# A change to a kernel

A Trainium2 kernel in raw Bass. Each change is traced through the code before it is run; then its result is given, and at the end why.

## The inputs

From the reference program:

~~~python
kernel_name = 'mk_adaln_ffn_d2_seqx_r4_87d449'
~~~

The reference program's inputs, by name, type and shape:

~~~text
x: float32 [64, 64, 1024]
cond_128: float32 [64, 128]
fside_S_0: float32 [64]
L0_cond_weight: float32 [64, 16, 9]
L0_cond_c_weight: float32 [64, 128]
L0_ffn_weight: float32 [1024, 1024]
L1_cond_W0: float32 [128, 128]
L1_cond_b0: float32 [128]
L1_cond_W1: float32 [128, 128]
L1_cond_b1: float32 [128]
L1_cond_W2: float32 [128, 8]
L1_cond_b2: float32 [8]
L1_cond_weight: float32 [8, 64, 64, 1]
L1_cond_bias_k: float32 [8, 64]
L1_ffn_W: float32 [1024, 1024]
L1_ffn_b: float32 [1024]
L1_ffn_A: float32 [1024, 32]
L1_ffn_Bmat: float32 [32, 1024]
L1_ffn_LiMEs: float32 [8, 32]
~~~

## The kernel

This version passes the check below. Parts that the changes do not touch are left out, as marked.

~~~python
from contextlib import ExitStack
import numpy as np
import concourse.bass as bass
from concourse import mybir
F32 = mybir.dt.float32
F16 = mybir.dt.float16
BF16 = mybir.dt.bfloat16
U32 = mybir.dt.uint32
I32 = mybir.dt.int32
ALU = mybir.AluOpType
ACT = mybir.ActivationFunctionType
AX = mybir.AxisListType
P = 128
B, CH, L = 64, 64, 1024
GRP, CG = 4, 16
TAPS = 9
PH = 8
MB = L // PH
MW = MB + 1
NT = B // 2
NL = L // P
HALF = L // 2
NK, HID = 8, 128
R, E = 32, 8
ZR = R + E
NTOK = B * CH
NANCH = NTOK // 2
NJ = NANCH // P
ZW = 64 + ZR
QMAX = 127.0
MAGIC = 12582912.0
EXPMASK = 0x7F800000
TOP = 13
RING = 6
KEPT = NT - RING
ORDER = tuple(range(KEPT, NT)) + tuple(range(KEPT))
NXB = 10
W_ABS, W_BOUND, W_SPLIT = 3, 11, 13
PACK = {}
PACK_W = 0
# ... lines 41 to 45 left out
def program(nc, x, x_phases, conv_taps, pack, w_nat, w_rows, w_q, mix_w, w_b, b_ffn, out):
    ctx = ExitStack()
    with ctx:
        ctx.enter_context(nc.allow_non_contiguous_dma(reason="small weights"))
        def sb(name, shape, dt):
            return ctx.enter_context(nc.sbuf_tensor(name, shape, dt))
        sems = {}
        def sem(name):
            if name not in sems:
                sems[name] = ctx.enter_context(nc.semaphore(name))
            return sems[name]
        def wait(eng, name, val):
            if val > 0:
                eng.wait_ge(sem(name), val)
# ... lines 60 to 84 left out
        b_rank = row_bias[0:R, :]
        ident = sb("ident", [P, P], F32)
        identb = sb("identb", [P, P], BF16)
        ones16 = sb("ones16", [P, 1], F16)
# ... lines 89 to 116 left out
        w_sum = sb("w_sum", [P, NL], F32)
        w_max = sb("w_max", [P, 1], F32)
        w_top = sb("w_top", [1, 1], F32)
        w_exp = sb("w_exp", [P, 1], F32)
        w_up = sb("w_up", [P, 1], F32)
# ... lines 122 to 150 left out
        ps = ctx.enter_context(nc.psum_tensor("ps", [P, 8 * 512], F32))
        def bank(n, k=1):
            return ps[:, n * 512:(n + k) * 512]
        ps_conv, ps_mix, ps_tr, ps_small, ps_dense = bank(0, 2), bank(2, 2), bank(4), bank(5), bank(6, 2)
        ps_trb = ps_tr.bitcast(BF16)
        ps_g = bank(2, 4)
        agg_dram = nc.dram_tensor("agg_scratch", [2, B, CH, 32], F32, kind="Internal").ap()
        aggb_dram = nc.dram_tensor("aggb_scratch", [B * CH], F32, kind="Internal").ap()
        x1_dram = nc.dram_tensor("x1_scratch", [NT, P, L], F32, kind="Internal").ap()
        x2_dram = nc.dram_tensor("x2_scratch", [KEPT, P, L], F32, kind="Internal").ap()
        def acc_bank(t, h):
            return bank(h) if t else bank(2 + h)
        def dense_bank(n, h):
            return bank(6 + h) if n % 2 == 0 else bank(h)
        def delta_bank(n, h):
            return bank(2 + 2 * (n % 2) + h)
        def x2_slot(n):
            return (KEPT + n) % RING
        def xb(n):
            s = n % NXB
            if s < 3:
                return x_ph[:, s, 0:L]
            return x_in[:, s - 3, :] if s < 6 else mix_late[:, s - 6, :]
# ... lines 174 to 177 left out
        def _(sp):
            def load_wq(o):
                sp.dma_start(wq_nat[:, o * L:(o + 1) * L], w_q[o * P:(o + 1) * P, :]).then_inc(sem(f"wq_loaded{o}"), 16)
            def load_phases(t):
                wait(sp, "conv_ready", t - 2)
                sp.dma_start(x_ph[:, t % 3, :], x_phases[t]).then_inc(sem(f"ph_loaded{t % 3}"), 16)
            def load_x(t):
                wait(sp, "x1_ready", 2 * (t - 2))
                sp.dma_start(x_in[:, t % 3, :], x_t[t]).then_inc(sem(f"x_loaded{t % 3}"), 16)
# ... lines 187 to 217 left out
            sp.wait_ge(sem("agg_b_saved"), 16)
            sp.dma_start(zT[64:ZW, :], aggb_dram.rearrange("(a n) -> a n", a=1).to_broadcast([ZR, NTOK])).then_inc(sem("z_bias_loaded"), 16)
            sp.dma_start(mixb_col[:, :], aggb_dram.rearrange("(t p) -> p t", p=P)).then_inc(sem("mixb_col_loaded"), 16)
            def save_x1(t):
                wait(sp, "x1_ready", 2 * t + 2)
                sp.dma_start(x1_dram[t], x1[:, t % 2, :]).then_inc(sem(f"x1_saved{t % 2}"), 16)
            def save_x2(t):
                wait(sp, "lo_ready", 2 * t + 2)
                sp.dma_start(x2_dram[t], ring[:, t % RING, :]).then_inc(sem(f"x2_moved{t % RING}"), 16)
            def load_w(j):
                if 2 <= j < NL + 2:
                    sp.wait_ge(sem("w_abs_ready"), j - 1)
                    sp.wait_ge(sem("w_sum_ready"), j - 1)
                elif j >= NL + 2:
                    sp.wait_ge(sem("w_lo_ready"), j - 1 - NL)
                k = j % NL
                sp.dma_start(wst[:, j % 2, :], (w_nat if j < NL else w_rows)[k * P:(k + 1) * P, :]).then_inc(sem(f"w_loaded{j % 2}"), 16)
# ... lines 235 to 246 left out
            def fetch_x2(n):
                t = ORDER[n]
                sp.wait_ge(sem("dense_ready"), 2 * (n - RING) + 2)
                sp.wait_ge(sem(f"x2_moved{t % RING}"), 16 * (t // RING + 1))
                sp.dma_start(ring[:, x2_slot(n), :], x2_dram[t]).then_inc(sem(f"x2_moved{x2_slot(n)}"), 16)
            load_phases(3)
            load_x(2)
            for c in range(1, NT + 2):
# ... lines 255 to 266 left out
                if c == 2:
                    sp.dma_start(bias_b[:, :], b_ffn.rearrange("(a l) -> a l", a=1).to_broadcast([P, L])).then_inc(sem("bias_loaded"), 16)
                if c == NT:
                    for n in range(3):
# ... lines 271 to 278 left out
        def _(pe):
            mm, tr = nc.tensor.matmul, nc.tensor.transpose
            def wq_transposed(o, h):
                pe.wait_ge(sem("wq_rounded"), o + 1)
                if o >= 1:
                    pe.wait_ge(sem("wqT_ready"), 2 * o - 1 + h)
                q = wq_nat[:, o * L:(o + 1) * L].rearrange("p (m e) -> p e m", e=PH)
                for p in range(4):
                    last = tr(bank(6 + h)[:, p * P:(p + 1) * P], q[:, 4 * h + p, :], ident[:, :])
                last.then_inc(sem("wqT_psum"), 1)
            def wq_scales_out(h):
                pe.wait_ge(sem("wq_rounded"), 4 * h + 4)
                pe.wait_ge(sem("agg_ready"), 4)
                if h == 0:
                    pe.wait_ge(sem("agg_b_ready"), 1)
                for o in range(4 * h, 4 * h + 4):
                    last = mm(ps_mix[:, o * P:(o + 1) * P], wq_scale[:, o:o + 1].to_broadcast([P, P]), ident[:, :], start=True, stop=True)
                last.then_inc(sem("wsc_psum"), 1)
            def agg_weights(j):
                if j >= 2:
                    pe.wait_ge(sem("agg_ready"), j - 1)
                else:
                    pe.wait_ge(sem("attT_ready"), 1)
                    pe.wait_ge(sem("kw_loaded"), 16)
                for h in range(2):
                    o = 32 * h + 8 * j
                    last = mm(bank(3 + j % 2)[h * B:(h + 1) * B, :], attT[:, :], kw[:, o * CH:(o + 8) * CH], start=True, stop=True)
                last.then_inc(sem("agg_psum"), 1)
            def conv(t):
# ... lines 308 to 310 left out
                for g in range(GRP):
                    if g % 2 == 0 and t > 2:
                        wait(pe, "f_ready", 2 * t - 3 + g // 2)
                    o = ps_conv[:, g * 2 * MB:(g + 1) * 2 * MB]
                    mm(o, conv_w[:, g, P:2 * P], xp[:, g, :, 0:MB], start=True, stop=False)
                    last = mm(o, conv_w[:, g, 0:P], xp[:, g, :, 1:MW], start=False, stop=True)
                last.then_inc(sem("conv_ready"), 1)
            def z_done(c):
                return max(2 * ((c - 2) // 2), 0)
            def row_total(t):
                wait(pe, "x1sum_ready", t + 1)
                wait(pe, "yinv_ready", min(t + 2, NT))
                top = x1sum[:, t % 2:t % 2 + 1].bitcast(BF16)[:, 1:2]
                mm(ps_small[:, 140:141], ones_b[:, :], top, start=True, stop=True).then_inc(sem("total_psum"), 1)
            def tokens_out(t):
                wait(pe, "yq_ready", t + 1)
                wait(pe, "yqT_ready", t)
                wait(pe, "z_ready", z_done(t + 1))
                if t == 0:
                    pe.wait_ge(sem("agg_ready"), 4)
                for s in range(8):
                    last = tr(ps_trb[:, s * P:(s + 1) * P], yq[:, s, :], identb[:, :])
                last.then_inc(sem("yqT_psum"), 1)
            def mix(t, h):
                if t == 0 and h == 0:
                    pe.wait_ge(sem("mixT_loaded"), 64)
                wait(pe, "x1_ready", 2 * t + 2)
                wait(pe, "lo_ready", 2 * t - 1 + h)
                for k in range(4):
                    ck = 4 * h + k
                    last = mm(ps_mix[:, ck * P:(ck + 1) * P], x1[:, t % 2, ck * P:(ck + 1) * P], mixT[:, t, :], start=True, stop=True)
                last.then_inc(sem("mix_ready"), 1)
            def int_product(t, h, lo=0, hi=PH):
                if lo == 0:
                    wait(pe, "yqT_ready", t + 1)
                    wait(pe, "f_ready", 2 * t - 1 + h)
                    if t == 0:
                        pe.wait_ge(sem("wqT_ready"), 8 * h + 8)
                        pe.wait_ge(sem("wsc_ready"), h + 1)
                    else:
                        wait(pe, "yb_ready", min(t + 2, NT))
                for p in range(lo, hi):
                    last = mm(acc_bank(t, h), yqT[:, p, :], wqT[:, p, h * HALF:(h + 1) * HALF], start=p == 0, stop=p == PH - 1)
                if hi == PH:
                    last.then_inc(sem("acc_ready"), 1)
            def max_rows(t):
                wait(pe, "rowmax_ready", t + 1)
                wait(pe, "bound_ready", 2 * (t - 2) + 1)
                tr(ps_small[0:8, 0:P], rowmax[:, :], ident[:, :]).then_inc(sem("rowmaxT_ready"), 1)
            def max_back(t):
                wait(pe, "chanmax_ready", t + 1)
                tr(ps_small[:, 128:136], chanmax_rep[:, :, :].rearrange("p a c -> p (a c)"), ident[0:8, 0:8]).then_inc(sem("max_psum"), 1)
            def z_bias_sums():
                pe.wait_ge(sem("z_w_ready"), 1)
                for n, c in ((0, 0), (1, 64)):
                    for k in range(NL):
                        last = mm(bank(6)[64:ZW, 0:1], z_w[:, k, c:c + ZR], ones16[:, 0:1],
                                  start=n == 0 and k == 0, stop=n == 1 and k == NL - 1)
                last.then_inc(sem("z_col_psum"), 1)
            def rank_pair(t):
                wait(pe, "lo_ready", 2 * t + 4)
                wait(pe, "z_ready", t)
                wait(pe, "yqT_ready", min(t + 3, NT))
                if t == 0:
                    pe.wait_ge(sem("z_w_ready"), 1)
                s = t % RING
                for k in range(NL):
                    mm(ps_tr[0:ZW, 0:2 * P], z_w[:, k, :], x2_cols[:, s:s + 2, 0, k, :], start=k == 0, stop=False, skip_group_check=True)
                for k in range(NL):
                    last = mm(ps_tr[0:ZR, 0:2 * P], z_w[:, k, 0:ZR], x2_cols[:, s:s + 2, 1, k, :],
                              start=False, stop=k == NL - 1, skip_group_check=True)
                last.then_inc(sem("z_psum"), 1)
            anchors = zT.rearrange("p (j a e) -> p j a e", a=P, e=2)
            def logits_out(j):
                wait(pe, "z_ready", 2 * j + 2)
                if j == 0:
                    pe.wait_ge(sem("gate_w_ready"), 1)
                    pe.wait_ge(sem("limesT_ready"), 1)
                o = 256 + j * 2 * E
                return mm(ps_small[:, o:o + 2 * E], anchors[0:ZR, j, :, 1], gate_w[:, :], start=True, stop=True)
            def dense(n, h, lo=0, hi=NL):
                if lo == 0:
                    if n == 0 and h == 0:
                        pe.wait_ge(sem("w_lo_ready"), NL)
                        pe.wait_ge(sem("wsum_ready"), 1)
                    if n == 1:
                        pe.wait_ge(sem("f_ready"), 2 * NT)
                    if n < RING:
                        pe.wait_ge(sem("lo_ready"), 2 * (KEPT + n) + 2)
                    else:
                        pe.wait_ge(sem(f"x2_moved{x2_slot(n)}"), 16 * (len(range(x2_slot(n), KEPT, RING)) + n // RING))
                    wait(pe, "folded", 2 * n - 3 + h)
                o = dense_bank(n, h)
                for k in range(lo, hi):
                    for i, (a, w) in enumerate(((0, 0), (0, 1), (1, 0))):
                        last = mm(o, x2_cols[:, x2_slot(n), a, k, :], ffn_wT[:, w, k, h * HALF:(h + 1) * HALF],
                                  start=k == 0 and i == 0, stop=k == NL - 1 and i == 2)
                if hi == NL:
                    last.then_inc(sem("dense_ready"), 1)
            def warm(n):
                for _ in range(n):
                    mm(bank(3)[:, 0:P], identb[:, :], identb[:, :], start=True, stop=True)
            pe.wait_ge(sem("ident_ready"), 2)
            warm(24)
            pe.wait_ge(sem("pack1_loaded"), 16)
            for g in range(GRP):
                last = mm(ps_small[:, 128 + g * B:128 + (g + 1) * B], pk[:, PACK["w_ctx"]][:, g * P:(g + 1) * P],
                          pk[:, PACK["condT"]], start=True, stop=True)
            last.then_inc(sem("ctx_psum"), 1)
            mm(bank(2)[:, 0:B], pk[:, PACK["mw0"]], pk[:, PACK["condT"]], start=True, stop=True).then_inc(sem("mlp_psum"), 1)
            pe.wait_ge(sem("h_act"), 1)
            mm(bank(2)[:, 64:64 + B], pk[:, PACK["mw1"]], h0[:, :], start=True, stop=True).then_inc(sem("mlp_psum"), 1)
            pe.wait_ge(sem("h_act"), 2)
            mm(bank(2)[0:B, 128:128 + NK], h1[:, :], pk[:, PACK["mw2"]], start=True, stop=True).then_inc(sem("mlp_psum"), 1)
            pe.wait_ge(sem("conv_w_loaded"), 16)
            conv(0)
            wq_transposed(0, 0)
            wq_transposed(0, 1)
            pe.wait_ge(sem("att_ready"), 1)
            tr(bank(2)[0:NK, 192:192 + B], att[:, :], ident[0:B, 0:B]).then_inc(sem("mlp_psum"), 1)
            wq_transposed(1, 0)
            wq_transposed(1, 1)
            warm(16)
            max_rows(0)
            conv(1)
            max_back(0)
            agg_weights(0)
            agg_weights(1)
            wq_transposed(2, 0)
            wq_transposed(2, 1)
            pe.wait_ge(sem("pack2_loaded"), 16)
            mm(bank(2)[0:B, 256:256 + CH], attT[:, :], pk[0:NK, PACK["mixb"]], start=True, stop=True).then_inc(sem("agg_b_psum"), 1)
            tr(bank(2)[0:R, 384:384 + E], pk[0:E, PACK["limes"]], ident[0:E, 0:E]).then_inc(sem("limesT_psum"), 1)
            agg_weights(2)
            agg_weights(3)
            wq_transposed(3, 0)
            wq_transposed(3, 1)
            wq_transposed(4, 0)
            wq_transposed(4, 1)
            max_rows(1)
            tokens_out(0)
            wq_scales_out(0)
            max_back(1)
            wq_transposed(5, 0)
            wq_transposed(5, 1)
            wq_transposed(6, 0)
            wq_transposed(6, 1)
            int_product(0, 0)
            wq_transposed(7, 0)
            wq_transposed(7, 1)
            wq_scales_out(1)
            conv(2)
            int_product(0, 1)
            pe.wait_ge(sem("s_max_ready"), 5)
            pe.wait_ge(sem("yinv_ready"), 2)
            tr(ps_small[0:5, 160:288], s_max[:, :], ident[:, :]).then_inc(sem("s_top_psum"), 1)
            logits_at = {c: [] for c in range(W_BOUND + 1, NT)}
            j = 0
            for c in logits_at:
                while 2 * j + 2 <= z_done(c - 1) and len(logits_at[c]) < 2:
                    logits_at[c].append(j)
                    j += 1
            for c in range(2, NT):
                if c > 2:
                    conv(c)
                if c == 2:
                    pe.wait_ge(sem("s_top_ready"), 1)
                    mm(ps_small[:, 300:305], s_top[:, 0:1].to_broadcast([5, P]), ident[0:5, 0:5], start=True, stop=True).then_inc(sem("s_top_psum"), 1)
                if c == 2:
                    tokens_out(c - 1)
                    pe.wait_ge(sem("s_scale_ready"), 1)
                if c > W_BOUND:
                    wait(pe, "yinv_ready", c)
                    for j in logits_at[c]:
                        logits_out(j)
                row_total(c - 2)
                if c == W_BOUND:
                    pe.wait_ge(sem("w_max_ready"), 1)
                    tr(ps_small[0:1, 160:288], w_max[:, :], ident[:, :]).then_inc(sem("w_top_psum"), 1)
                if c > 2:
                    tokens_out(c - 1)
                if c == W_BOUND:
                    pe.wait_ge(sem("bound_ready"), 2 * (c - 2) + 1)
                    pe.wait_ge(sem("w_top_ready"), 1)
                    mm(ps_small[:, 300:301], w_top[:, 0:1].to_broadcast([1, P]), ident[0:1, 0:1], start=True, stop=True).then_inc(sem("w_top_psum"), 1)
                mix(c - 2, 0)
                mix(c - 2, 1)
                int_product(c - 1, 0, 0, 3)
                max_rows(c)
                int_product(c - 1, 0, 3, 8)
                max_back(c)
                int_product(c - 1, 1)
                if c == 2:
                    z_bias_sums()
                if c % 2 == 1:
                    rank_pair(c - 3)
                if c == W_BOUND:
                    pe.wait_ge(sem("w_sum_ready"), NL)
                    for o in range(NL):
                        last = mm(ps_dense[:, o * P:(o + 1) * P], w_sum[:, o:o + 1].to_broadcast([P, P]), ident[:, :], start=True, stop=True)
                    last.then_inc(sem("wsum_psum"), 1)
            dense(0, 0, 0, 5)
            row_total(NT - 2)
            tokens_out(NT - 1)
            mix(NT - 2, 0)
            mix(NT - 2, 1)
            dense(0, 0, 5, 8)
            int_product(NT - 1, 0)
            int_product(NT - 1, 1)
            dense(0, 1, 0, 4)
            row_total(NT - 1)
            mix(NT - 1, 0)
            mix(NT - 1, 1)
            dense(0, 1, 4, 8)
            dense(1, 0, 0, 2)
            pe.wait_ge(sem("bound_ready"), 2 * NT - 1)
            logits_out(NJ - 2)
            rank_pair(NT - 2)
            dense(1, 0, 2, 5)
            logits_out(NJ - 1).then_inc(sem("logits_psum"), 1)
            dense(1, 0, 5, 8)
            pe.wait_ge(sem("gmax_ready"), 2)
            tr(ps_small[0:2, 0:P], gmx[:, 0:2], ident[:, :]).then_inc(sem("g_top_psum"), 1)
            dense(1, 1, 0, 2)
            pe.wait_ge(sem("g_top_ready"), 1)
            mm(ps_small[:, 128:130], g_top[:, 0:1].to_broadcast([2, P]), ident[0:2, 0:2], start=True, stop=True).then_inc(sem("g_top_psum"), 1)
            dense(1, 1, 2, 8)
            dense(2, 0)
            dense(2, 1)
            pe.wait_ge(sem("gate_ready"), 1)
            for j in range(NJ):
                last = tr(ps_g[0:E, j * P:(j + 1) * P], gate[:, 7, j, :], ident[:, :])
            last.then_inc(sem("gateT_psum"), 1)
            dense(3, 0, 0, 5)
            for k in (3, 0, 1, 2):
                pe.wait_ge(sem("gateT_ready"), 2)
                mm(ps_g[0:R, k * 512:(k + 1) * 512], limes_n[:, :], gateT[k // 2][:, (k % 2) * 512:(k % 2 + 1) * 512],
                   start=True, stop=True).then_inc(sem("pmix_psum"), 1)
            dense(3, 0, 5, 8)
            dense(3, 1)
            dense(4, 0, 0, 3)
            pe.wait_ge(sem("z_max_ready"), 4)
            tr(ps_small[0:NT, 0:R], z_max[:, :], ident[0:R, 0:R]).then_inc(sem("z_top_psum"), 1)
            dense(4, 0, 3, 5)
            pe.wait_ge(sem("z_top_ready"), 1)
            mm(ps_small[:, 128:128 + NT], z_top[:, 0:1].to_broadcast([NT, P]), ident[0:NT, 0:NT], start=True, stop=True).then_inc(sem("z_top_psum"), 1)
            dense(4, 0, 5, 8)
            def delta(n):
                t = ORDER[n]
                pe.wait_ge(sem("z_parts_ready"), (t // 8 + 1) % 4 + 1)
                if n < 2:
                    pe.wait_ge(sem("b_parts_ready"), 2)
                    pe.wait_ge(sem("z_exp_ready"), 1)
                wait(pe, "out_ready", 2 * (n - 1))
                for h in range(2):
                    last = mm(delta_bank(n, h), z_parts[:, t * P:(t + 1) * P], b_parts[:, h * HALF:(h + 1) * HALF], start=True, stop=True)
                last.then_inc(sem("delta_ready"), 1)
            dense(4, 1)
            delta(0)
            for n in range(5, 8):
                dense(n, 0)
                delta(2 * n - 9)
                dense(n, 1)
                if n < 7:
                    delta(2 * n - 8)
            for n in range(8, NT):
                if n < NT - 1:
                    dense(n, 0)
                    delta(n - 2)
                    dense(n, 1)
                else:
                    dense(n, 0)
                    delta(n - 2)
                    delta(n - 1)
                    dense(n, 1, 0, 2)
                    delta(n)
                    dense(n, 1, 2, 8)
        @block.scalar
        def _(act):
            A = nc.scalar.activation
            def wq_out(o):
                for h in range(2):
                    act.wait_ge(sem("wqT_psum"), 2 * o + h + 1)
                    A(wqT[:, 4 * h:4 * h + 4, o * P:(o + 1) * P], bank(6 + h).rearrange("p (e c) -> p e c", e=4),
                      ACT.Identity, bias=neg_magic[:, 0:1]).then_inc(sem("wqT_ready"), 1)
            def wsc_out(h):
                act.wait_ge(sem("wsc_psum"), h + 1)
                A(wsc_b[:, h * HALF:(h + 1) * HALF], bank(2 + h), ACT.Copy).then_inc(sem("wsc_ready"), 1)
            def agg_out(j):
                act.wait_ge(sem("agg_psum"), j + 1)
                A(agg[:, :, 8 * j:8 * j + 8].rearrange("b i o -> b o i"),
                  bank(3 + j % 2).rearrange("b (o i) -> b o i", o=8), ACT.Copy).then_inc(sem("agg_ready"), 1)
            def row_sums(t):
                wait(act, "x1_ready", 2 * t + 2)
                wait(act, "total_psum", t - 1)
                wait(act, "x1sum_ready", t)
                wait(act, "w_sum_ready", min(t + 2 - W_ABS, NL))
                A(abs_junk[:, :], x1[:, t % 2, :], ACT.Abs, accum_out=x1sum[:, t % 2:t % 2 + 1]).then_inc(sem("x1sum_ready"), 1)
            def tokens_sb(t):
                wait(act, "yqT_psum", t + 1)
                wait(act, "acc_ready", 2 * t)
                A(yqT[:, :, :].rearrange("m p (s c) -> m s p c", s=8),
                  ps_trb.rearrange("m (s p c) -> m s p c", s=8, p=PH), ACT.Copy).then_inc(sem("yqT_ready"), 1)
            def high(t, h):
                wait(act, "mix_ready", 2 * t + 1 + h)
                if h == 0:
                    wait(act, "t_ready", 2 * t + 2)
                    if t >= RING:
                        act.wait_ge(sem("z_psum"), (t - RING) // 2 + 1)
                        act.wait_ge(sem(f"x2_moved{t % RING}"), 16 * (t // RING))
                A(x2_cols[:, t % RING, 0, 4 * h:4 * h + 4, :].rearrange("p c t -> p (c t)"), bank(2 + h),
                  ACT.Copy, scale=t_up[:, t % 4:t % 4 + 1]).then_inc(sem("hi_ready"), 1)
            def scale_rows(t):
                wait(act, "yinv_ready", t + 1)
                wait(act, "yq_ready", t)
                for s in range(8):
                    last = A(yv[:, s, :], yb[:, s, :], ACT.Copy, scale=yinv[:, s:s + 1])
                last.then_inc(sem("yv_ready"), 1)
            def w_abs(k):
                act.wait_ge(sem(f"w_loaded{k % 2}"), 16 * (k // 2 + 1))
                act.wait_ge(sem("x1sum_ready"), k + W_ABS - 1)
                A(abs_junk[:, :], wst[:, k % 2, :], ACT.Abs, accum_out=w_part[:, k:k + 1]).then_inc(sem("w_abs_ready"), 1)
            def w_sums(k):
                act.wait_ge(sem("w_abs_ready"), k + 1)
                A(abs_junk[:, :], wst[:, k % 2, :], ACT.Copy, accum_out=w_sum[:, k:k + 1]).then_inc(sem("w_sum_ready"), 1)
            def w_high(k):
                act.wait_ge(sem("w_scale_ready"), 2)
                act.wait_ge(sem(f"w_loaded{k % 2}"), 16 * ((NL + k) // 2 + 1))
                A(ffn_wT[:, 0, k, :], wst[:, k % 2, :], ACT.Copy, scale=w_up[:, 0:1]).then_inc(sem("w_hi_ready"), 1)
            def token_bias(n):
                if n == 0:
                    act.wait_ge(sem("mixb_col_loaded"), 16)
                    act.wait_ge(sem("wsum_ready"), 1)
                wait(act, "xb_fixed", n)
                t = ORDER[n]
                A(row_bias[:, :], wsum_b[:, :], ACT.Copy, scale=mixb_col[:, t:t + 1]).then_inc(sem("row_bias_ready"), 1)
            def z_bias(k):
                if k == 0:
                    act.wait_ge(sem("z_bias_loaded"), 16)
                    act.wait_ge(sem("z_col_ready"), 1)
                cols = zT[64:ZW, k * 1024:(k + 1) * 1024]
                A(cols, cols, ACT.Copy, scale=z_col[64:ZW, :]).then_inc(sem("z_bias_ready"), 1)
# ... lines 653 to 684 left out
            for c in range(2, NT):
# ... lines 686 to 705 left out
                if 0 <= c - W_ABS < NL:
                    w_sums(c - W_ABS)
                if c == W_BOUND + 1:
                    act.wait_ge(sem("wsum_psum"), 1)
                    A(wsum_b[:, :], ps_dense, ACT.Copy).then_inc(sem("wsum_ready"), 1)
# ... lines 711 to 733 left out
            def z_high(i, k):
                act.wait_ge(sem("z_scaled"), i + 1)
                for n in range(2):
                    A(z_parts[n * R:(n + 1) * R, k * 1024:(k + 1) * 1024], zT[0:R, k * 1024:(k + 1) * 1024], ACT.Copy).then_inc(sem("z_high"), 1)
            def store(n):
                act.wait_ge(sem("out_ready"), 2 * n + 2)
                act.dma_start(out_t[ORDER[n]], xb(n)).then_inc(sem(f"xb_moved{n % NXB}"), 16)
# ... lines 741 to 764 left out
        def _(pool):
            g = nc.gpsimd
            g.memset(ident[:, :], 0.0).then_inc(sem("ident_zero"), 1)
            g.memset(identb[:, :], 0.0).then_inc(sem("ident_zero"), 1)
            pool.wait_ge(sem("ident_zero"), 2)
            for m in (ident, identb):
                g.affine_select(out=m[:, :], in_=m[:, :], compare_op=ALU.not_equal, fill=1.0, base=0,
                                pattern=[[-1, P]], channel_multiplier=1).then_inc(sem("ident_ready"), 1)
            g.memset(neg_magic[:, :], -MAGIC).then_inc(sem("magic_ready"), 1)
            def mixT_zero(e):
                g.memset(mixT[e * CH:(e + 1) * CH, :, (1 - e) * CH:(2 - e) * CH], 0.0).then_inc(sem("mixT_zeroed"), 1)
# ... lines 776 to 783 left out
            def add_layer0(t, h):
                wait(pool, "f_ready", 2 * t + h + 1)
                if h == 0:
                    wait(pool, f"x_loaded{t % 3}", 16 * (t // 3 + 1))
                    wait(pool, "mix_ready", 2 * t - 2)
                    wait(pool, "x1sum_ready", t - 1)
                    wait(pool, f"x1_saved{t % 2}", 16 * (t // 2))
                s = slice(h * HALF, (h + 1) * HALF)
                g.tensor_tensor(x1[:, t % 2, s], x_in[:, t % 3, s], f16[:, s], ALU.add).then_inc(sem("x1_ready"), 1)
            def w_low(k):
                pool.wait_ge(sem("w_hi_ready"), k + 1)
                src = wst[:, k % 2, :]
                g.tensor_scalar(src, src, w_up[:, 0:1], None, ALU.mult).then_inc(sem("w_scaled"), 1)
                pool.wait_ge(sem("w_scaled"), k + 1)
                g.tensor_tensor(ffn_wT[:, 1, k, :], src, ffn_wT[:, 0, k, :], ALU.subtract).then_inc(sem("w_lo_ready"), 1)
            def add_biases(n):
                if n == 0:
                    pool.wait_ge(sem("bias_loaded"), 16)
                pool.wait_ge(sem(f"xb_moved{n % NXB}"), 32 * (n // NXB) + 16)
                g.tensor_tensor(xb(n), xb(n), bias_b[:, :], ALU.add).then_inc(sem("xb_biased"), 1)
                pool.wait_ge(sem("xb_biased"), n + 1)
                pool.wait_ge(sem("row_bias_ready"), n + 1)
                g.tensor_tensor(xb(n), xb(n), row_bias[:, :], ALU.add).then_inc(sem("xb_fixed"), 1)
# ... lines 807 to 819 left out
        def _(dve):
            v = nc.vector
            chain = [0]
            def link(ins):
                chain[0] += 1
                ins.then_inc(sem("vector_chain"), 1)
                dve.wait_ge(sem("vector_chain"), chain[0])
            dve.wait_ge(sem("ident_ready"), 2)
            v.memset(gate_w[:, :], 0.0).then_inc(sem("gate_w_zeroed"), 1)
            dve.wait_ge(sem("gate_w_zeroed"), 1)
            v.tensor_copy(gate_w[R:ZR, 0:E], ident[R:ZR, R:ZR]).then_inc(sem("gate_w_ready"), 1)
            v.tensor_reduce(set_mask[:, :], ident[:, :].rearrange("p (s c) -> p s c", c=CG), AX.X, ALU.add).then_inc(sem("masks_ready"), 1)
            def wq_maxima(o):
                dve.wait_ge(sem(f"wq_loaded{o}"), 16)
                v.tensor_reduce(wq_max[:, o:o + 1], wq_nat[:, o * L:(o + 1) * L], AX.X, ALU.max, apply_absolute_value=True).then_inc(sem("wq_max_ready"), 1)
            def wq_scales(o):
                dve.wait_ge(sem("wq_max_ready"), o + 1)
                v.tensor_scalar(wq_scale[:, o:o + 1], wq_max[:, o:o + 1], 1.0 / QMAX, 1e-30, ALU.mult, ALU.max).then_inc(sem("wq_scale_ready"), 1)
            def wq_inverse(o):
                dve.wait_ge(sem("wq_scale_ready"), o + 1)
                v.reciprocal(wq_inv[:, o:o + 1], wq_scale[:, o:o + 1]).then_inc(sem("wq_inv_ready"), 1)
            def wq_round(o):
                dve.wait_ge(sem("wq_inv_ready"), o + 1)
                s = wq_nat[:, o * L:(o + 1) * L]
                v.tensor_scalar(s, s, wq_inv[:, o:o + 1], MAGIC, ALU.mult, ALU.add).then_inc(sem("wq_rounded"), 1)
            def channel_bias():
                dve.wait_ge(sem("ctx_psum"), 1)
                v.tensor_tensor(ybias[:, :, :].rearrange("p b g -> p g b"), ps_small[:, 128:128 + GRP * B].rearrange("p (g b) -> p g b", g=GRP),
                                pk[:, PACK["fside"]].unsqueeze(2).to_broadcast([P, GRP, B]), ALU.add).then_inc(sem("ybias_ready"), 1)
                dve.wait_ge(sem("ybias_ready"), 1)
            def attention_logits():
                dve.wait_ge(sem("mlp_psum"), 3)
                v.tensor_tensor(att[:, :], bank(2)[0:B, 128:128 + NK], pk[0:B, PACK["mb2"]], ALU.add).then_inc(sem("att_logits_ready"), 1)
                dve.wait_ge(sem("att_logits_ready"), 1)
                v.tensor_reduce(att_s[:, 0:1], att[:, :], AX.X, ALU.max, negate=True).then_inc(sem("att_logits_ready"), 1)
            def attention():
                dve.wait_ge(sem("att_exp_ready"), 1)
                link(v.tensor_reduce(att_s[:, 1:2], att_e[:, :], AX.X, ALU.add))
                link(v.reciprocal(att_s[:, 2:3], att_s[:, 1:2]))
                v.tensor_scalar(att[:, :], att_e[:, :], att_s[:, 2:3], None, ALU.mult).then_inc(sem("att_ready"), 1)
            def small_maxima():
                link(v.memset(s_max[:, :], 0.0))
                dve.wait_ge(sem("pack2_loaded"), 16)
                dve.wait_ge(sem("flat_loaded"), 32)
                for n, src in enumerate((pk[:, PACK["w8"]], pk[:, PACK["a"]], pk[0:E, PACK["limes"]], b_flat[:, :], kw_flat[:, :])):
                    v.tensor_reduce(s_max[0:E if n == 2 else P, n:n + 1], src, AX.X, ALU.max, apply_absolute_value=True).then_inc(sem("s_max_ready"), 1)
            def small_scales():
                dve.wait_ge(sem("s_top_psum"), 2)
                v.tensor_scalar(scal[:, 0:1], ps_small[:, 304:305], 1.0, None, ALU.mult).then_inc(sem("scal_ready"), 1)
                link(v.tensor_scalar(s_exp[:, :], ps_small[:, 300:304], 1e-20, None, ALU.max))
                link(v.tensor_scalar(s_exp[:, :].bitcast(U32), s_exp[:, :].bitcast(U32), EXPMASK, None, ALU.bitwise_and))
                v.tensor_scalar(s_up[:, :].bitcast(I32), s_exp[:, :].bitcast(I32), -1.0, float((254 + TOP) << 23), ALU.mult, ALU.add).then_inc(sem("s_scale_ready"), 1)
                v.tensor_scalar(s_down[:, :].bitcast(I32), s_exp[:, :].bitcast(I32), float(-(TOP << 23)), None, ALU.add).then_inc(sem("s_scale_ready"), 1)
                dve.wait_ge(sem("scal_ready"), 1)
                dve.wait_ge(sem("s_scale_ready"), 2)
            def rank_weights():
                dve.wait_ge(sem("rank_hi_ready"), 2)
                v.scalar_tensor_tensor(z_w[:, :, 64:64 + R], pk[:, PACK["a"]].rearrange("p (k r) -> p k r", k=NL), s_up[:, 1:2],
                                       z_w[:, :, 0:R], ALU.mult, ALU.subtract)
                v.scalar_tensor_tensor(z_w[:, :, 64 + R:64 + ZR], pk[:, PACK["w8"]].rearrange("p (k r) -> p k r", k=NL), s_up[:, 0:1],
                                       z_w[:, :, R:ZR], ALU.mult, ALU.subtract).then_inc(sem("z_w_ready"), 1)
            def delta_weights():
                dve.wait_ge(sem("rank_hi_ready"), 4)
                v.scalar_tensor_tensor(b_parts[R:2 * R, :], b_rank, s_up[0:R, 3:4], b_parts[0:R, :], ALU.mult, ALU.subtract).then_inc(sem("b_parts_ready"), 1)
                v.tensor_scalar(limes_n[:, :], pk[0:E, PACK["limes"]], s_up[0:E, 2:3], 2.0 ** -(TOP + 1), ALU.mult, ALU.mult).then_inc(sem("b_parts_ready"), 1)
            def conv_bias(t):
                wait(dve, "conv_ready", t + 1)
                wait(dve, "yv_ready", t)
                v.tensor_tensor(yb[:, :, :].rearrange("p (b g) m -> p b g m", b=2), ps_conv.rearrange("p (g b m) -> p b g m", g=GRP, b=2),
                                ybias[:, 2 * t:2 * t + 2, :].unsqueeze(3).to_broadcast([P, 2, GRP, MB]), ALU.add).then_inc(sem("yb_ready"), 1)
            def row_max(t):
                wait(dve, "yb_ready", t + 1)
                wait(dve, "rowmaxT_ready", t)
                v.tensor_reduce(rowmax[:, :], yb[:, :, :], AX.X, ALU.max, apply_absolute_value=True).then_inc(sem("rowmax_ready"), 1)
            def chan_max(t):
                wait(dve, "rowmaxT_ready", t + 1)
                wait(dve, "max_psum", t)
                v.tensor_reduce(chanmax[:, :], ps_small[0:8, 0:P].rearrange("p (a c) -> p c a", a=PH), AX.X, ALU.max).then_inc(sem("chanmax_half"), 1)
                wait(dve, "chanmax_half", t + 1)
                v.tensor_copy(chanmax_rep[:, :, :], chanmax[:, :].unsqueeze(1).to_broadcast([8, PH, CG])).then_inc(sem("chanmax_ready"), 1)
            def scales(t):
                wait(dve, "max_psum", t + 1)
                v.tensor_scalar(yscale[:, :], ps_small[:, 128:136], 1.0 / QMAX, 1e-30, ALU.mult, ALU.max).then_inc(sem("yscale_ready"), 1)
                v.tensor_tensor_reduce(tok_junk[:, :], ps_small[:, 128:136], set_mask[:, :], scale=1.0 / QMAX, scalar=0.0,
                                       op0=ALU.mult, op1=ALU.add, accum_out=tok_scale[:, t % 4:t % 4 + 1]).then_inc(sem("tok_scale_ready"), 1)
                wait(dve, "yscale_ready", t + 1)
                wait(dve, "tok_scale_ready", t + 1)
                wait(dve, "yv_ready", t)
                v.reciprocal(yinv[:, :], yscale[:, :]).then_inc(sem("yinv_ready"), 1)
            def rounded(t):
                wait(dve, "yv_ready", t + 1)
                wait(dve, "yqT_psum", t)
                v.tensor_scalar(yq[:, :, :].rearrange("p s m -> p (s m)"), yv[:, :, :].rearrange("p s m -> p (s m)"), MAGIC, -MAGIC,
                                ALU.add, ALU.add).then_inc(sem("yq_ready"), 1)
            def layer0(t, h):
                wait(dve, "acc_ready", 2 * t + h + 1)
                if t == 0:
                    dve.wait_ge(sem("wsc_ready"), h + 1)
                wait(dve, "tok_scale_ready", t + 1)
                wait(dve, "x1_ready", 2 * t + h - 1)
                s = slice(h * HALF, (h + 1) * HALF)
                v.scalar_tensor_tensor(f16[:, s], acc_bank(t, h), tok_scale[:, t % 4:t % 4 + 1], wsc_b[:, s], ALU.mult, ALU.mult).then_inc(sem("f_ready"), 1)
            def tile_bound(t):
                wait(dve, "total_psum", t + 1)
                v.tensor_scalar(bound[:, 0:1], ps_small[:, 140:141], scal[:, 0:1], 1e-20, ALU.mult, ALU.max).then_inc(sem("bound_ready"), 1)
            def tile_scale(t):
                wait(dve, "bound_ready", 2 * t + 1)
                v.tensor_scalar(bound[:, 1:2].bitcast(U32), bound[:, 0:1].bitcast(U32), EXPMASK, None, ALU.bitwise_and).then_inc(sem("bound_ready"), 1)
                wait(dve, "bound_ready", 2 * t + 2)
                v.tensor_scalar(t_up[:, t % 4:t % 4 + 1].bitcast(I32), bound[:, 1:2].bitcast(I32), -1.0, float((254 + TOP) << 23), ALU.mult, ALU.add).then_inc(sem("t_ready"), 1)
                v.tensor_scalar(t_down[:, t:t + 1].bitcast(I32), bound[:, 1:2].bitcast(I32), float(-(TOP << 23)), None, ALU.add).then_inc(sem("t_ready"), 1)
            def low(t, h):
                wait(dve, "hi_ready", 2 * t + h + 1)
                v.scalar_tensor_tensor(x2_cols[:, t % RING, 1, 4 * h:4 * h + 4, :].rearrange("p k t -> p (k t)"), bank(2 + h),
                                       t_up[:, t % 4:t % 4 + 1], x2_cols[:, t % RING, 0, 4 * h:4 * h + 4, :].rearrange("p k t -> p (k t)"),
                                       ALU.mult, ALU.subtract).then_inc(sem("lo_ready"), 1)
            def rank_out(t):
                for i in range(2):
                    wait(dve, "z_psum", t // 2 + 1)
                    wait(dve, "t_ready", 2 * t + 4)
                    wait(dve, "z_bias_ready", t // 8 + 1)
                    wait(dve, "z_ready", t + i)
                    cols = slice((t + i) * P, (t + i + 1) * P)
                    v.scalar_tensor_tensor(z_lo[:, :], ps_tr[64:ZW, i * P:(i + 1) * P], t_down[64:ZW, t + i:t + i + 1], zT[64:ZW, cols],
                                           ALU.mult, ALU.add).then_inc(sem("z_lo_ready"), 1)
                    wait(dve, "z_lo_ready", t + i + 1)
                    v.scalar_tensor_tensor(zT[0:ZR, cols], ps_tr[0:ZR, i * P:(i + 1) * P], t_down[0:ZR, t + i:t + i + 1],
                                           z_lo[:, :], ALU.mult, ALU.add).then_inc(sem("z_ready"), 1)
            def fold(n, h):
                dve.wait_ge(sem("dense_ready"), 2 * n + h + 1)
                dve.wait_ge(sem("xb_fixed"), n + 1)
                t = ORDER[n]
                buf = xb(n)[:, h * HALF:(h + 1) * HALF]
                v.scalar_tensor_tensor(buf, dense_bank(n, h), unscale[:, t:t + 1], buf, ALU.mult, ALU.add).then_inc(sem("folded"), 1)
            wq_maxima(0)
            wq_scales(0)
            wq_maxima(1)
            wq_inverse(0)
            wq_scales(1)
            wq_round(0)
            wq_inverse(1)
            channel_bias()
            wq_round(1)
            attention_logits()
            attention()
            wq_maxima(2)
            wq_scales(2)
            conv_bias(0)
            wq_inverse(2)
            row_max(0)
            wq_round(2)
            wq_maxima(3)
            wq_scales(3)
            dve.wait_ge(sem("masks_ready"), 1)
            chan_max(0)
            wq_inverse(3)
            wq_maxima(4)
            wq_round(3)
            wq_scales(4)
            scales(0)
            wq_inverse(4)
            wq_maxima(5)
            wq_round(4)
            wq_scales(5)
            conv_bias(1)
            wq_inverse(5)
            row_max(1)
            wq_round(5)
            wq_maxima(6)
            wq_scales(6)
            rounded(0)
            wq_inverse(6)
            chan_max(1)
            wq_round(6)
            wq_maxima(7)
            wq_scales(7)
            scales(1)
            wq_inverse(7)
            small_maxima()
            wq_round(7)
            layer0(0, 0)
            rounded(1)
            layer0(0, 1)
            for c in range(2, NT):
                if c > 2:
                    rounded(c - 1)
                if c >= 4 and c % 2 == 0:
                    rank_out(c - 4)
                if c == 2:
                    dve.wait_ge(sem("s_top_psum"), 1)
                    v.tensor_reduce(s_top[:, :], ps_small[0:5, 160:288], AX.X, ALU.max).then_inc(sem("s_top_ready"), 1)
                conv_bias(c)
                if c == 2:
                    small_scales()
                if c == W_BOUND:
                    dve.wait_ge(sem("w_top_psum"), 1)
                    v.tensor_reduce(w_top[:, :], ps_small[0:1, 160:288], AX.X, ALU.max).then_inc(sem("w_top_ready"), 1)
                tile_bound(c - 2)
                if c == W_BOUND:
                    dve.wait_ge(sem("w_top_psum"), 2)
                    link(v.tensor_scalar(w_exp[:, :], ps_small[:, 300:301], 1e-20, None, ALU.max))
                row_max(c)
                tile_scale(c - 2)
                if c == W_BOUND:
                    link(v.tensor_scalar(w_exp[:, :].bitcast(U32), w_exp[:, :].bitcast(U32), EXPMASK, None, ALU.bitwise_and))
                    v.tensor_scalar(w_up[:, :].bitcast(I32), w_exp[:, :].bitcast(I32), -1.0, float((254 + TOP) << 23), ALU.mult, ALU.add).then_inc(sem("w_scale_ready"), 1)
                    v.tensor_scalar(w_down[:, :].bitcast(I32), w_exp[:, :].bitcast(I32), float(-(TOP << 23)), None, ALU.add).then_inc(sem("w_scale_ready"), 1)
                if c == 2:
                    rank_weights()
                chan_max(c)
                low(c - 2, 0)
                scales(c)
                if c % 2:
                    low(c - 2, 1)
                    layer0(c - 1, 0)
                else:
                    layer0(c - 1, 0)
                    low(c - 2, 1)
                layer0(c - 1, 1)
                if c == 8:
                    delta_weights()
                if c == W_BOUND - 1:
                    dve.wait_ge(sem("w_abs_ready"), NL)
                    v.tensor_reduce(w_max[:, :], w_part[:, :], AX.X, ALU.max).then_inc(sem("w_max_ready"), 1)
            rank_out(NT - 4)
            rounded(NT - 1)
            tile_bound(NT - 2)
            tile_scale(NT - 2)
            low(NT - 2, 0)
            low(NT - 2, 1)
            layer0(NT - 1, 0)
            layer0(NT - 1, 1)
            tile_bound(NT - 1)
            tile_scale(NT - 1)
            dve.wait_ge(sem("t_ready"), 2 * NT)
            dve.wait_ge(sem("w_scale_ready"), 2)
            link(v.tensor_scalar(unscale[:, :], t_down[:, :], w_down[:, 0:1], None, ALU.mult))
            low(NT - 1, 0)
            low(NT - 1, 1)
            fold(0, 0)
            fold(0, 1)
            rank_out(NT - 2)
            dve.wait_ge(sem("logits_psum"), 1)
            logits = ps_small[:, 256:512].rearrange("p (j w e) -> p j w e", w=2, e=E)
            h_log, d_log, lg, ex, pr, mk, wt, gt = (gate[:, n] for n in range(8))
            flat = lambda a: a.rearrange("p j e -> p (j e)")
            link(v.tensor_scalar(h_log, logits[:, :, 0, :], s_down[:, 0:1], None, ALU.mult))
            v.tensor_scalar(d_log, logits[:, :, 1, :], s_down[:, 1:2], None, ALU.mult).then_inc(sem("logits_read"), 1)
            dve.wait_ge(sem("bias_loaded"), 16)
            link(v.tensor_tensor(h_log, h_log, bias_b[:, 0:E].unsqueeze(1).to_broadcast([P, NJ, E]), ALU.add))
            v.tensor_reduce(gmx[:, 0:1], h_log, AX.XY, ALU.max, apply_absolute_value=True).then_inc(sem("gmax_ready"), 1)
            dve.wait_ge(sem("logits_read"), 1)
            v.tensor_reduce(gmx[:, 1:2], d_log, AX.XY, ALU.max, apply_absolute_value=True).then_inc(sem("gmax_ready"), 1)
            dve.wait_ge(sem("g_top_psum"), 1)
            v.tensor_reduce(g_top[:, :], ps_small[0:2, 0:P], AX.X, ALU.max).then_inc(sem("g_top_ready"), 1)
            fold(1, 0)
            dve.wait_ge(sem("g_top_psum"), 2)
            link(v.tensor_scalar(gmx[:, 4:6], ps_small[:, 128:130], 1e-6, None, ALU.max))
            link(v.reciprocal(gmx[:, 6:8], gmx[:, 4:6]))
            link(v.tensor_scalar(flat(h_log), flat(h_log), gmx[:, 6:7], 0.5, ALU.mult, ALU.mult))
            link(v.tensor_scalar(flat(d_log), flat(d_log), gmx[:, 7:8], 0.5, ALU.mult, ALU.mult))
            link(v.tensor_tensor(lg, h_log, d_log, ALU.add))
            link(v.tensor_reduce(gsm[:, 0, :], lg, AX.X, ALU.max))
            v.tensor_tensor(lg, lg, gsm[:, 0, :].unsqueeze(2).to_broadcast([P, NJ, E]), ALU.subtract).then_inc(sem("gate_in_ready"), 1)
            dve.wait_ge(sem("gate_exp_ready"), 1)
            link(v.tensor_reduce(gsm[:, 1, :], ex, AX.X, ALU.add))
            link(v.reciprocal(gsm[:, 2, :], gsm[:, 1, :]))
            link(v.tensor_tensor(pr, ex, gsm[:, 2, :].unsqueeze(2).to_broadcast([P, NJ, E]), ALU.mult))
            for j in range(NJ):
                last = v.max(top8[:, j, :], pr[:, j, :])
            link(last)
            v.tensor_tensor(mk, pr, top8[:, :, 1:2].to_broadcast([P, NJ, E]), ALU.subtract).then_inc(sem("gate_in_ready"), 1)
            dve.wait_ge(sem("gate_exp_ready"), 2)
            link(v.tensor_scalar(flat(mk), flat(mk), 1.0, None, ALU.add))
            link(v.reciprocal(flat(mk), flat(mk)))
            link(v.tensor_tensor(wt, pr, mk, ALU.mult))
            link(v.tensor_reduce(gsm[:, 3, :], wt, AX.X, ALU.add))
            link(v.tensor_scalar(gsm[:, 4, :], gsm[:, 3, :], 1e-9, None, ALU.add))
            link(v.reciprocal(gsm[:, 5, :], gsm[:, 4, :]))
            v.tensor_tensor(gt, wt, gsm[:, 5, :].unsqueeze(2).to_broadcast([P, NJ, E]), ALU.mult).then_inc(sem("gate_ready"), 1)
            fold(1, 1)
            fold(2, 0)
            fold(2, 1)
            def z_mixed(i, k):
                dve.wait_ge(sem("pmix_psum"), i + 1)
                zk = zT[0:R, k * 1024:(k + 1) * 1024].rearrange("p (a e) -> p a e", e=2)
                link(v.tensor_tensor(zk, zk, ps_g[0:R, k * 512:(k + 1) * 512].unsqueeze(2).to_broadcast([R, 512, 2]), ALU.mult))
                v.tensor_reduce(z_max[:, 8 * k:8 * k + 8], zT[0:R, k * 1024:(k + 1) * 1024].rearrange("p (t c) -> p t c", c=P),
                                AX.X, ALU.max, apply_absolute_value=True).then_inc(sem("z_max_ready"), 1)
            z_mixed(0, 3)
            z_mixed(1, 0)
            z_mixed(2, 1)
            z_mixed(3, 2)
            fold(3, 0)
            dve.wait_ge(sem("z_top_psum"), 1)
            v.tensor_reduce(z_top[:, :], ps_small[0:NT, 0:R], AX.X, ALU.max).then_inc(sem("z_top_ready"), 1)
            fold(3, 1)
            dve.wait_ge(sem("z_top_psum"), 2)
            v.tensor_scalar(z_exp[:, :], ps_small[:, 128:128 + NT], 1e-20, None, ALU.max).then_inc(sem("z_exp_ready"), 1)
            dve.wait_ge(sem("z_exp_ready"), 1)
            link(v.tensor_scalar(z_exp[:, :].bitcast(U32), z_exp[:, :].bitcast(U32), EXPMASK, None, ALU.bitwise_and))
            link(v.tensor_scalar(z_up[:, :].bitcast(I32), z_exp[:, :].bitcast(I32), -1.0, float((254 + TOP) << 23), ALU.mult, ALU.add))
            def z_scale(k):
                zk = zT[0:R, k * 1024:(k + 1) * 1024].rearrange("p (t c) -> p t c", c=P)
                v.tensor_tensor(zk, zk, z_up[0:R, 8 * k:8 * k + 8].unsqueeze(2).to_broadcast([R, 8, P]), ALU.mult).then_inc(sem("z_scaled"), 1)
            def z_low(i, k):
                dve.wait_ge(sem("z_high"), 2 * i + 2)
                s = slice(k * 1024, (k + 1) * 1024)
                v.tensor_tensor(z_parts[2 * R:3 * R, s], zT[0:R, s], z_parts[0:R, s], ALU.subtract).then_inc(sem("z_parts_ready"), 1)
            def finish(n, hs=(0, 1), inc="out_ready"):
                dve.wait_ge(sem("delta_ready"), n + 1)
                t = ORDER[n]
                if inc == "out_ready":
                    dve.wait_ge(sem("folded"), 2 * n + hs[-1] + 1)
                for h in hs:
                    buf = xb(n)[:, h * HALF:(h + 1) * HALF]
                    v.scalar_tensor_tensor(buf, delta_bank(n, h), unscale_d[:, t:t + 1], buf, ALU.mult, ALU.add).then_inc(sem(inc), 1)
# ... lines 1137 to 1175 left out
def kernel(**inputs):
# ... lines 1177 to 1190 left out
    rows = dict(
        condT=f["cond_128"].T,
        w_ctx=_np.broadcast_to(f["L0_cond_c_weight"].T.reshape(P, GRP, 1, CG), (P, GRP, PH, CG)).reshape(P, GRP * P),
        fside=_np.tile(f["fside_S_0"].reshape(GRP, CG).T, (PH, 1)),
# ... lines 1195 to 1207 left out
    for name, a in laid.items():
        a = _np.ascontiguousarray(a)
        arrays[f"in_{name}"] = a
        args.append(nc.dram_tensor(f"in_{name}", a.shape, _mybir.dt.from_np(a.dtype), kind="ExternalInput").ap())
    args.append(nc.dram_tensor("out", (B, CH, L), F32, kind="ExternalOutput").ap())
# ... lines 1213 to 1216 left out
~~~

## The check

Each version is built for the chip and then run in the instruction-level simulator with its race detector on. The run must end, and the outputs must be finite and agree with the reference within bounds. A version can fail by a data race, a semaphore race, a deadlock, NaN or inf, wrong values, a read of memory that it has not written, or a refusal by the build. The simulator fills memory that was never written with NaN and refuses most reads of bytes that still belong to an earlier tile.

## Change 1, to the kernel above

~~~diff
--- before.py
+++ after.py
@@ -464,7 +464,7 @@
             pe.wait_ge(sem("s_max_ready"), 5)
             pe.wait_ge(sem("yinv_ready"), 2)
             tr(ps_small[0:5, 160:288], s_max[:, :], ident[:, :]).then_inc(sem("s_top_psum"), 1)
-            logits_at = {c: [] for c in range(W_BOUND + 1, NT)}
+            logits_at = {c: [] for c in range(W_BOUND + 2, NT)}
             j = 0
             for c in logits_at:
                 while 2 * j + 2 <= z_done(c - 1) and len(logits_at[c]) < 2:
@@ -479,20 +479,17 @@
                 if c == 2:
                     tokens_out(c - 1)
                     pe.wait_ge(sem("s_scale_ready"), 1)
-                if c > W_BOUND:
+                if c == W_BOUND + 1:
+                    wait(pe, "yinv_ready", c)
+                    pe.wait_ge(sem("w_top_ready"), 1)
+                    mm(ps_small[:, 300:301], w_top[:, 0:1].to_broadcast([1, P]), ident[0:1, 0:1], start=True, stop=True).then_inc(sem("w_top_psum"), 1)
+                if c > W_BOUND + 1:
                     wait(pe, "yinv_ready", c)
                     for j in logits_at[c]:
                         logits_out(j)
                 row_total(c - 2)
-                if c == W_BOUND:
-                    pe.wait_ge(sem("w_max_ready"), 1)
-                    tr(ps_small[0:1, 160:288], w_max[:, :], ident[:, :]).then_inc(sem("w_top_psum"), 1)
                 if c > 2:
                     tokens_out(c - 1)
-                if c == W_BOUND:
-                    pe.wait_ge(sem("bound_ready"), 2 * (c - 2) + 1)
-                    pe.wait_ge(sem("w_top_ready"), 1)
-                    mm(ps_small[:, 300:301], w_top[:, 0:1].to_broadcast([1, P]), ident[0:1, 0:1], start=True, stop=True).then_inc(sem("w_top_psum"), 1)
                 mix(c - 2, 0)
                 mix(c - 2, 1)
                 int_product(c - 1, 0, 0, 3)
@@ -502,6 +499,10 @@
                 int_product(c - 1, 1)
                 if c == 2:
                     z_bias_sums()
+                if c == W_BOUND:
+                    pe.wait_ge(sem("w_max_ready"), 1)
+                    wait(pe, "yinv_ready", c + 1)
+                    tr(ps_small[0:1, 160:288], w_max[:, :], ident[:, :]).then_inc(sem("w_top_psum"), 1)
                 if c % 2 == 1:
                     rank_pair(c - 3)
                 if c == W_BOUND:
@@ -1015,12 +1016,12 @@
                     dve.wait_ge(sem("w_top_psum"), 1)
                     v.tensor_reduce(w_top[:, :], ps_small[0:1, 160:288], AX.X, ALU.max).then_inc(sem("w_top_ready"), 1)
                 tile_bound(c - 2)
-                if c == W_BOUND:
+                if c == W_BOUND + 1:
                     dve.wait_ge(sem("w_top_psum"), 2)
                     link(v.tensor_scalar(w_exp[:, :], ps_small[:, 300:301], 1e-20, None, ALU.max))
                 row_max(c)
                 tile_scale(c - 2)
-                if c == W_BOUND:
+                if c == W_BOUND + 1:
                     link(v.tensor_scalar(w_exp[:, :].bitcast(U32), w_exp[:, :].bitcast(U32), EXPMASK, None, ALU.bitwise_and))
                     v.tensor_scalar(w_up[:, :].bitcast(I32), w_exp[:, :].bitcast(I32), -1.0, float((254 + TOP) << 23), ALU.mult, ALU.add).then_inc(sem("w_scale_ready"), 1)
                     v.tensor_scalar(w_down[:, :].bitcast(I32), w_exp[:, :].bitcast(I32), float(-(TOP << 23)), None, ALU.add).then_inc(sem("w_scale_ready"), 1)
@@ -1036,6 +1037,9 @@
                     layer0(c - 1, 0)
                     low(c - 2, 1)
                 layer0(c - 1, 1)
+                if c == W_BOUND:
+                    dve.wait_ge(sem("w_top_psum"), 1)
+                    v.tensor_reduce(w_top[:, :], ps_small[0:1, 160:288], AX.X, ALU.max).then_inc(sem("w_top_ready"), 1)
                 if c == 8:
                     delta_weights()
                 if c == W_BOUND - 1:
~~~

### Trace

1. The diff, in order.
 - PE prologue: the keys of `logits_at` start at `W_BOUND + 2` = 13 rather than 12. This touches `ps_small` columns from 256.
 - PE loop, top: at c == 12 a new block waits `yinv_ready` 12 and `w_top_ready` 1, then writes `ps_small[:, 300:301]` and increments `w_top_psum`. Logits are issued only for c > 12.
 - PE loop: at c == 11 the transpose into `ps_small[0:1, 160:288]` and the broadcast matmul are both removed. The waits that leave with them are `w_max_ready` 1, `bound_ready` 19 and `w_top_ready` 1.
 - PE loop, late: at c == 11, after `int_product(10, 1)`, the transpose returns behind `w_max_ready` 1 and `wait(pe, "yinv_ready", c + 1)`, which is 12.
 - DVE loop: the read of column 300, the mask and the `w_up`/`w_down` writes move from c == 11 to c == 12. The hunk's leading lines, `dve.wait_ge(sem("w_top_psum"), 1)` and the `tensor_reduce` into `w_top`, are context and stay.
 - DVE loop, end: after `layer0(c - 1, 1)` at c == 11 a second copy of that wait and reduce is added.

2. Logits schedule. `z_done(c)` is `max(2 * ((c - 2) // 2), 0)`. For c = 13, `z_done(12)` = 10, so j = 0 and 1 are taken out of 0..4 allowed. For c = 14, `z_done(13)` = 10 gives j = 2, 3. For c = 31, `z_done(30)` = 28 allows j up to 13. NJ = 4096/2/128 = 16, and j = 14 and 15 are issued after the loop. Nineteen keys of two each cover 14 values, and the limit catches up well before c = 31. No logits block is lost.

3. Does column 300 or 160:288 now collide with logits? Logits j write columns 256 + 16j, so j = 0 and 1 cover 256:288 and j = 2 covers 288:304. Logits start at c = 13, behind `wait(pe, "yinv_ready", 13)`, which needs `scales(12)`. On DVE, `scales(12)` comes later in the c = 12 body than the read of `ps_small[:, 300:301]`, and that read is followed by the `link` wait. The overlap is ordered, if the loop gets there.

4. Who increments `w_top_psum`? In the printed code only two PE instructions do: the transpose and the one-column matmul. After the change the first is at the end of PE trip c = 11 and the second is at the top of PE trip c = 12. PE is a single program-ordered stream, so the value is 0 until the late transpose of trip 11 completes.

5. DVE trip c = 11, in order. `rounded(10)` runs; c is odd, so there is no `rank_out`. `conv_bias(11)` brings `yb_ready` to 12. Then the retained `if c == W_BOUND:` issues `dve.wait_ge(sem("w_top_psum"), 1)`. After it come `tile_bound(9)`, `row_max(11)`, `tile_scale(9)`, `chan_max(11)`, `low(9, 0)`, `scales(11)`, `low(9, 1)`, `layer0(10, ...)`, and the new second reduce. Everything in that list lies behind the wait.

6. Can PE reach the transpose without those DVE instructions? PE trip c = 11:
 - `conv(11)`: its opening lines are partly left out. The visible wait is `f_ready` 2·11 − 3 + g//2 = 19 or 20. `layer0(9, 0)` and `layer0(9, 1)`, in DVE trip 10, supply 19 and 20.
 - `row_total(9)` waits `x1sum_ready` 10 and `yinv_ready` 11; `scales(10)` in trip 10 gives 11.
 - `tokens_out(10)` waits `yq_ready` 11, given by `rounded(10)`; `z_done(11)` = 8 was met by earlier `rank_out` calls.
 - `mix(9, 0)` and `mix(9, 1)` wait `lo_ready` 17 and 18, given by `low(8, ...)` in trip 10.
 - `int_product(10, 0, 0, 3)` waits `yqT_ready` 11, `f_ready` 19 and `yb_ready` 12; `conv_bias(11)` is ahead of the DVE wait, so that count is met.
 - `max_rows(11)` waits `rowmax_ready` 12 and `bound_ready` 2·9 + 1 = 19. The twelfth `rowmax_ready` increment is `row_max(11)`, and the 19th `bound_ready` increment is `tile_bound(9)`. Both are behind the DVE wait of step 5.
 PE stops at `max_rows(11)`, with the transpose still further down.

7. Suppose `max_rows(11)` were somehow passed: is the cycle still there? The transpose itself waits `yinv_ready` 12. `yinv_ready` grows by one per `scales(t)`, so 12 is `scales(11)`, also behind the DVE wait. `max_back(11)` needs `chanmax_ready` 12, likewise behind it. The cycle closes in three independent places.

8. Is the retained reduce really at c == 11 rather than part of a removed block? The kernel text shows `if c == W_BOUND:` above `dve.wait_ge(sem("w_top_psum"), 1)`, just after `small_scales()`. The diff marks neither line removed and does not touch that `if`. The later hunk adds a copy at the trip's end. A move was evidently meant, but the source half stayed in place.

9. Could a left-out Scalar or Pool line increment `w_top_psum`? Its meaning, PSUM written by TensorE, and both printed counts 1 and 2 are accounted for by the two PE instructions in the passing version. A third increment could already make the old wait for 2 ambiguous. Nothing printed suggests one.

10. Anything earlier? Trips c = 2 to 10 are unchanged on PE and DVE, and the prologue change only alters a Python table. The old transpose before `tokens_out(10)` is merely absent, so no new access is made before the stop. The moved `w_scale_ready` increments and the second write of `w_top` are never reached. No race, wrong value or refused operand precedes the stall; the moved instructions keep the shapes and memories of the passing ones.

11. Weighing: DVE holds at `w_top_psum` >= 1 in trip 11, while PE holds at `max_rows(11)` for DVE results that follow that wait. The counts leave no schedule that escapes it. The forecast is a deadlock at c = 11, certain and met before any other possible fault.

Verdict before the run: it deadlocks (chance of passing: 2 in 100).

### Result

The version deadlocked.

~~~text
DeadlockException: Deadlock detected!
simulate(): machine quiescent with 7 timeline(s) still parked — deadlock:
  Core 0: DVE waits for PE, PE waits for DVE.
  Core 0: DVE is stuck at I-7127 (TensorReduce, kernel.py:1017): w_top_psum (Sem194) is 0 and must be >= 1. PE I-1517 (Matmult, kernel.py:505) would add 1, but comes 18 instructions after I-1495, where PE is stuck; 1 more instruction would add to it.
  Core 0: PE is stuck at I-1495 (EventSemaphore, just before kernel.py:359): rowmax_ready (Sem165) is 11 and must be >= 12. DVE I-7132 (TensorReduce, kernel.py:894) would add 1, but comes 3 instructions after I-7127, where DVE is stuck; 20 more instructions would add to it.
  Core 0: PL is stuck at I-6182 (EventSemaphore, just before kernel.py:793): f_ready (Sem187) is 20 and must be >= 21. DVE I-7157 (TensorScalarPtr, kernel.py:922) would add 1, but comes 18 instructions after I-7127, where DVE is stuck; 43 more instructions would add to it.
  Core 0: ACT is stuck at I-5357 (EventSemaphore, just before kernel.py:622): t_ready (Sem224) is 18 and must be >= 20. DVE I-7136 (TensorScalarPtr, kernel.py:930) would add 1, but comes 5 instructions after I-7127, where DVE is stuck; 45 more instructions would add to it.
  Core 0: SP is stuck at I-189 (DMACopy, kernel.py:223): x1_ready (Sem129) is 20 and must be >= 22. PL I-6184 (TensorTensor, kernel.py:793) would add 1, but comes 2 instructions after I-6182, where PL is stuck; 43 more instructions would add to it.
~~~

## Trying a fix

Step 5 found it, with step 8: DVE waits at I-7127 for `w_top_psum` 1, while PE, at `rowmax_ready` 11 of 12, is 18 instructions short of the transpose. A repair that keeps the late transpose must drop the early wait and reduce; here the copy at the trip's end is kept.

~~~diff
--- before.py
+++ after.py
@@ -1013,7 +1013,4 @@
                 if c == 2:
                     small_scales()
-                if c == W_BOUND:
-                    dve.wait_ge(sem("w_top_psum"), 1)
-                    v.tensor_reduce(w_top[:, :], ps_small[0:1, 160:288], AX.X, ALU.max).then_inc(sem("w_top_ready"), 1)
                 tile_bound(c - 2)
                 if c == W_BOUND + 1:
~~~

DVE now runs trip 11 through `scales(11)`, so PE passes `max_rows(11)` and gets `yinv_ready` 12 before the transpose. The remaining reduce supplies `w_top_ready` 1 for trip 12, and the read of column 300 precedes `row_max(12)`, which holds back PE's `max_rows(12)`. The new risk is the later `w_scale_ready`: a left-out Scalar call of `w_high` may ask for it early, though `W_SPLIT` 13 makes that unlikely. No printed wait then closes a cycle. Chance of passing: 90 in 100.

The patched version passed the check.

The run confirms that trip 11 gets past both stalls and that the outputs agree; the patched version was not run on a chip. The patch cures the fault and keeps the whole move, giving up only the early reduce. A repair on PE, with the transpose back ahead of `max_rows(11)`, would undo part of the change. Where `w_high` is called was a guess at left-out lines; the pass shows no stall there.

## Why change 1 failed

Each engine takes its own stream in order, so a wait cannot depend on an increment that needs work behind that wait; the rule comes from the code. Before the change the transpose stood right after `row_total(9)` and ahead of `max_rows(11)`, and needed `w_max_ready` 1 from DVE trip 10. The Trainium skill's hang-debugging page lists unsatisfiable semaphore waits as a cause of hangs, so a chip would be expected to hang too; not run.

The trace in hindsight. The forecast was right. Steps 5, 6 and 8 decided it, and they hold. Step 6 passed `conv(11)` with its opening lines left out; the message settles that, since PE got past it. Step 9 argued that no unseen line adds to `w_top_psum`; the message counts one further increment besides the transpose, which matches the two PE instructions. Step 7's further closures, at `max_back(11)` and at the transpose's own `yinv_ready` 12, fit the code but were not reached. The trace named no second fault, and the patched version showed none.

To carry over. When a producer is moved later on one engine, find every wait for its increment on any engine, including those left as unchanged context, and check that nothing the producer now stands behind needs, directly or through a further engine, work issued after such a wait.
